# A change to a kernel

A Trainium2 kernel in Tile. Each change is traced through the code before it is run; then its result is given, and at the end why.

## The reference

~~~python
import numpy as np
import jax
import jax.numpy as jnp
def _softmax(x, axis=-1):
    return jax.nn.softmax(x, axis=axis)
def _gelu(x):
    return jax.nn.gelu(x, approximate=True)
def _silu(x):
    return jax.nn.silu(x)
def _sigmoid(x):
    return jax.nn.sigmoid(x)
def _layernorm(x, axis=-1, eps=1e-05):
    m = jnp.mean(x, axis=axis, keepdims=True)
    v = jnp.var(x, axis=axis, keepdims=True)
    return (x - m) / jnp.sqrt(v + eps)
def _scatter_add(tgt, idx, src, axis=0):
    return tgt.at[idx].add(src)
def _segment_sum(src, seg, n):
    return jax.ops.segment_sum(src, seg, n)
kernel_name = 'mk_adaln_ffn_d1_seqx_r4_50c2d7'
def setup_inputs(seed: int=0):
    np.random.seed(seed)
    _w = jnp.asarray
    def _rec_inputs():
        import jax
        import jax.numpy as jnp
        _rk = jax.random.key(seed)
        x = -1.394e-06 + 0.9999 * jax.random.normal(jax.random.fold_in(_rk, 1), (16, 256, 512), jnp.float32)
        _lenS = 256 - jax.random.randint(jax.random.fold_in(_rk, 7), (16,), 0, max(1, 256 // 4) + 1, jnp.int32)
        _lenS2 = 256 - jax.random.randint(jax.random.fold_in(_rk, 8), (16,), 0, max(1, 256 // 4) + 1, jnp.int32)
        cond_2048 = -0.00499425 + 1.0058 * jax.random.normal(jax.random.fold_in(_rk, 11), (16, 512), jnp.float32)
        return (x, cond_2048)
    x, cond_2048 = _rec_inputs()
    def _L0_cond_setup():
        import jax, jax.numpy as jnp
        import numpy as np
        B, T, D = (16, 128, 512)
        key = jax.random.key(seed)
        k0, k1, k2, k3 = jax.random.split(key, 4)
        scale = 1.0 / np.sqrt(D)
        return {'initial_state': jax.random.normal(k0, (B, D), jnp.float32), 'inputs': jax.random.normal(k1, (B, T, D), jnp.float32), 'W_ih': jax.random.normal(k2, (D, 3 * D), jnp.float32) * scale, 'W_hh': jax.random.normal(k3, (D, 3 * D), jnp.float32) * scale, 'b_ih': jnp.zeros((3 * D,), jnp.float32), 'b_hh': jnp.zeros((3 * D,), jnp.float32)}
    _L0_cond_all = _L0_cond_setup()
    _L0_cond_in = {k: v for k, v in _L0_cond_all.items() if k in ('W_ih', 'W_hh', 'b_ih', 'b_hh')}
    del _L0_cond_all
    def _L0_ffn_setup():
        import jax, jax.numpy as jnp
        import numpy as np
        NUM_EXPERTS = 16
        C = 1.0
        key = jax.random.key(seed)
        k1, k2, k3 = jax.random.split(key, 3)
        b, s, h = (4, 512, 512)
        return {'x': jax.random.normal(k1, (b, s, h), dtype=jnp.float32), 'router_w': jax.random.normal(k2, (h, NUM_EXPERTS), dtype=jnp.float32) * 0.02, 'router_b': jnp.zeros((NUM_EXPERTS,), dtype=jnp.float32), 'expert_w': jax.random.normal(k3, (h, h), dtype=jnp.float32) * 0.02, 'expert_b': jnp.zeros((h,), dtype=jnp.float32)}
    _L0_ffn_all = _L0_ffn_setup()
    _L0_ffn_in = {k: v for k, v in _L0_ffn_all.items() if k in ('router_w', 'router_b', 'expert_w', 'expert_b')}
    del _L0_ffn_all
    return {'x': x, 'cond_2048': cond_2048, 'L0_cond_W_ih': _L0_cond_in['W_ih'], 'L0_cond_W_hh': _L0_cond_in['W_hh'], 'L0_cond_b_ih': _L0_cond_in['b_ih'], 'L0_cond_b_hh': _L0_cond_in['b_hh'], 'L0_ffn_router_w': _L0_ffn_in['router_w'], 'L0_ffn_router_b': _L0_ffn_in['router_b'], 'L0_ffn_expert_w': _L0_ffn_in['expert_w'], 'L0_ffn_expert_b': _L0_ffn_in['expert_b']}
def reference(x, cond_2048, L0_cond_W_ih, L0_cond_W_hh, L0_cond_b_ih, L0_cond_b_hh, L0_ffn_router_w, L0_ffn_router_b, L0_ffn_expert_w, L0_ffn_expert_b):
    import jax
    import jax.numpy as jnp
    def _L0_cond_ref(initial_state, inputs, W_ih, W_hh, b_ih, b_hh):
        import jax, jax.numpy as jnp
        import numpy as np
        B, T, D = (16, 128, 512)
        def cell(h, x):
            gi = x @ W_ih + b_ih
            gh = h @ W_hh + b_hh
            i_r, i_z, i_n = jnp.split(gi, 3, axis=-1)
            h_r, h_z, h_n = jnp.split(gh, 3, axis=-1)
            r = jax.nn.sigmoid(i_r + h_r)
            z = jax.nn.sigmoid(i_z + h_z)
            n = jnp.tanh(i_n + r * h_n)
            h_new = (1.0 - z) * n + z * h
            return (h_new, h_new)
        xs = jnp.swapaxes(inputs, 0, 1)
        _, hs = jax.lax.scan(cell, initial_state, xs)
        return jnp.swapaxes(hs, 0, 1)
    def _L0_ffn_ref(x, router_w, router_b, expert_w, expert_b):
        import jax, jax.numpy as jnp
        import numpy as np
        NUM_EXPERTS = 16
        C = 1.0
        b, s, h = x.shape
        bs = b * s
        k = min(int(bs * C / NUM_EXPERTS), bs)
        xf = x.reshape(bs, h)
        logits = xf @ router_w + router_b
        S = jax.nn.softmax(logits, axis=-1)
        G, idx = jax.lax.top_k(S.T, k)
        tokens = xf[idx]
        out = jnp.einsum('ekh,hd->ekd', tokens, expert_w) + expert_b
        weighted = G[..., None] * out
        y = jnp.zeros((bs, h), dtype=x.dtype).at[idx.reshape(-1)].add(weighted.reshape(-1, h))
        return y.reshape(b, s, h)
    x = x + _L0_ffn_ref(_L0_cond_ref(cond_2048, x, L0_cond_W_ih, L0_cond_W_hh, L0_cond_b_ih, L0_cond_b_hh), L0_ffn_router_w, L0_ffn_router_b, L0_ffn_expert_w, L0_ffn_expert_b)
    return x
_drawn_inputs = setup_inputs
def setup_inputs(seed=0):
    import zlib
    import numpy as np
    out = dict(_drawn_inputs(seed))
    spreads = {'L0_cond_b_ih': (0.0, 0.8),
     'L0_cond_b_hh': (0.0, 0.8),
     'L0_ffn_router_b': (0.0, 0.8),
     'L0_ffn_expert_b': (0.0, 0.718)}
    factors = {'cond_2048': 8.0, 'L0_cond_W_hh': 4.561, 'L0_ffn_router_w': 3.627}
    for name, (base, spread) in spreads.items():
        noise = np.random.default_rng([zlib.crc32(name.encode()), seed]).standard_normal(out[name].shape)
        drawn = base * np.exp(spread * noise) if base else spread * noise
        out[name] = jnp.asarray(drawn.astype(out[name].dtype))
    for name, factor in factors.items():
        out[name] = (out[name] * factor).astype(out[name].dtype)
    return out
~~~

## The kernel

This version passes the check below. Parts that the changes do not touch are left out, as marked.

~~~python
from contextlib import ExitStack
import concourse.bass as bass
import concourse.tile as tile
from concourse import mybir
from concourse.masks import make_identity
from concourse._compat import with_exitstack
F32 = mybir.dt.float32
BF16 = mybir.dt.bfloat16
F16 = mybir.dt.float16
I32 = mybir.dt.int32
AF = mybir.ActivationFunctionType
ALU = mybir.AluOpType
AX = mybir.AxisListType
@with_exitstack
def kernel_body(
    ctx: ExitStack,
    tc: tile.TileContext,
    x: bass.AP,
    cond: bass.AP,
    w_ih: bass.AP,
    w_hh: bass.AP,
    b_ih: bass.AP,
# ... lines 23 to 28 left out
):
    nc = tc.nc
    B, T, D = x.shape
    E = router_w.shape[1]
    P = 128
    QD = 32
    KC = D // P
    TG = P // B
    NG = T // TG
    TOPK = min(B * T // E, B * T)
    const = ctx.enter_context(tc.tile_pool(name="const", bufs=1))
    xs = const.tile([P, NG, D], F32, name="xs")
    ht = const.tile([P, NG, KC, P], F32, name="ht")
    HD = D // 2
    ewr = const.tile([P, KC, E + D], F32, name="ewr")
    lg = const.tile([P, E, NG], F32, name="lg")
    eb = const.tile([P, D], F32, name="eb")
    tot = const.tile([P, NG], F32, name="tot")
    QG = NG * E // P
    GH = P // E
    ident = const.tile([P, P], F32, name="ident")
    same_f = const.tile([P, P], F32, name="same_f")
    same_h = const.tile([P, P], F16, name="same_h")
    row_of = const.tile([P, GH], F32, name="row_of")
    ones_b = const.tile([P, B], F32, name="ones_b")
    zero = const.tile([P, QD], BF16, name="zero")
    nc.gpsimd.memset(zero, 0.0)
    def make_masks():
        make_identity(nc, ident)
        nc.gpsimd.memset(ones_b, 1.0)
        shift = GH.bit_length() - 1
        at = xs[:, RING - 3, 0:3].bitcast(I32)
        nc.gpsimd.iota(at[:, 0:1], pattern=[[0, 1]], base=0, channel_multiplier=1)
        nc.vector.tensor_single_scalar(at[:, 1:2], at[:, 0:1], shift, ALU.logical_shift_right)
        nc.vector.tensor_single_scalar(at[:, 2:3], at[:, 0:1], GH - 1, ALU.bitwise_and)
        at_f = xs[:, RING - 2, 0:3]
        nc.vector.tensor_copy(at_f, at)
        to_i = xs[:, RING - 2, P : 3 * P].bitcast(I32).rearrange("p (o e h) -> p o e h", o=2, h=GH)
        nc.gpsimd.iota(to_i[:, 0, :, :], pattern=[[1, E], [0, GH]], base=0, channel_multiplier=0)
        nc.gpsimd.iota(to_i[:, 1, :, :], pattern=[[0, E], [1, GH]], base=0, channel_multiplier=0)
        to = xs[:, RING - 3, P : 3 * P].rearrange("p (o n) -> p o n", o=2)
        nc.vector.tensor_copy(to, to_i.rearrange("p o e h -> p o (e h)"))
        nc.vector.tensor_scalar(same_f, to[:, 0, :], at_f[:, 1:2], None, ALU.is_equal)
        nc.vector.tensor_copy(same_h, same_f)
        nc.vector.tensor_scalar(row_of, to[:, 1, 0:GH], at_f[:, 2:3], None, ALU.is_equal)
    def begin_sums(bank):
        n = bank.shape[-1]
        for j in range(KC):
            nc.tensor.matmul(
                bank[QD * j : QD * (j + 1)],
                zero,
                zero[:, 0:E].unsqueeze(1).to_broadcast([P, n // E, E]),
                start=True,
                stop=True,
                tile_position=(0, QD * j),
            )
    early_groups = list(range(16))
    late_groups = [g for g in range(NG) if g not in early_groups]
    AHEAD = 6
    RING = NG - 5
    def wide(g):
        return ht[:, g, :, :].rearrange("p k d -> p (k d)")
    ps_m = ctx.enter_context(tc.tile_pool(name="ps_m", bufs=2, space=bass.MemoryType.PSUM))
    def late_part(g, pe, k, cols):
        for j in range(KC):
            q = slice(QD * j, QD * (j + 1))
            nc.tensor.matmul(
                pe[q, cols],
                ht[:, g, k, q],
                ewr[:, k, E:][:, cols],
                start=False,
                stop=(k == KC - 1),
                tile_position=(0, QD * j),
                skip_group_check=True,
            )
    whole, halves_d = slice(0, D), [slice(0, HD), slice(HD, D)]
    quarters = [slice(P * i, P * (i + 1)) for i in range(KC)]
    late_items = [(g, whole) for g in late_groups[:-1]] + [(late_groups[-1], half) for half in halves_d]
    late = []
# ... lines 108 to 110 left out
    def late_begin(pool):
        g, cols = late_items[len(late_done) + len(late)]
        pe = pool.tile([P, D], F32, name="pe", tag="pe")
        nc.scalar.copy(pe[:, cols], eb[:, cols])
        late.append(pe)
    def late_parts():
        for i, (g, cols) in enumerate(late_items):
            pe = late[0]
            for k in range(KC):
                for part in [cols] if gated or cols != whole else quarters:
                    late_part(g, pe, k, part)
                    if k == KC - 1 and part.stop == cols.stop:
                        if i + 2 < len(late_items):
                            late_begin(ps_m if (i + 2) % 6 < 2 else late_pool[0])
                        late.pop(0)
                        late_done.append((g, cols))
# ... lines 127 to 133 left out
    def expert_for(n):
        for _ in range(n):
            next(parts, None)
    with (
        tc.tile_pool(name="wts", bufs=1) as wts,
        tc.tile_pool(name="xa", bufs=1) as xap,
        tc.tile_pool(name="xT", bufs=2) as xtp,
        tc.tile_pool(name="gates", bufs=1) as gp,
        tc.tile_pool(name="states", bufs=1) as sp,
        tc.tile_pool(name="ps_g", bufs=1, space=bass.MemoryType.PSUM) as ps_g,
    ):
        hs = sp.tile([P, KC, 2 * TG + 1, B], F32, name="hs")
        def slot(s):
            return 1 + (s - 1) % (2 * TG) if s else 0
        wih = wts.tile([P, KC, 3, D], F32, name="wih")
        whh = wts.tile([P, KC, 3, D], F32, name="whh")
        bias = wts.tile([P, 4, P], F32, name="bias")
# ... lines 151 to 153 left out
        rb = wts.tile([P, E], F32, name="rb")
        b_raw = xs[0:2, RING - 8 : RING - 5, :]
        b_n = xs[0:1, RING - 5, :]
        c0 = xs[:, RING - 4, 0:P]
        ones = wts.tile([2, QD], F32, name="ones")
        nc.vector.memset(ones, 1.0)
        r_bank, n_bank, z_bank, x_bank0, x_bank1, l_bank = banks = [
            ps_g.tile([P, D], F32, name=f"gates{i}") for i in range(6)
        ]
        rr, hn, zz = ([bank[:, P * i : P * (i + 1)] for i in range(2)] for bank in (r_bank, n_bank, z_bank))
        lgt = l_bank[:, 0:P]
        def quadrant(j, m=QD):
            return slice(QD * j, QD * j + m)
        def columns(ap, j):
            return ap.rearrange("p (c j i) -> p j c i", j=KC, i=QD)[:, j]
        def load_rows(dst, src, form):
            rows = src.rearrange(form, c=KC)
            for h in range(2):
                ks = slice(KC // 2 * h, KC // 2 * (h + 1))
                queues[h].dma_start(out=dst[:, ks, :], in_=rows[:, ks, :])
        xT = {}
        def load_xa(g, xa, j, qs):
            for o in range(2):
                q = QD * j + B * o
                qs[o].dma_start(
                    out=xa[q : q + B],
                    in_=x[:, g * TG + o : (g + 1) * TG : 2, j * P : (j + 1) * P],
                )
        def load_x(g, j, s):
            cols = slice(j * P, (j + 1) * P)
            nc.gpsimd.tensor_copy(xs[0:1, g, cols][:, 0:1], hs[0:1, 0, slot(s), 0:1])
            nc.sync.dma_start(out=xs[:, g, cols], in_=x[:, g * TG : (g + 1) * TG, cols])
        def new_xa():
            return xap.tile([P, TG // 2, P], F32, name="xa")
        def turn_x(g, xa, pairs=slice(0, TG // 2)):
            if g not in xT:
                xT[g] = xtp.tile([P, TG // 2, P], F32, name="xt")
            nc.vector.transpose(
                xT[g][:, pairs, :].rearrange("p q (c r) -> p q c r", c=KC),
                xa[:, pairs, :].rearrange("p q (i c) -> p q c i", c=KC),
            )
        queues = (nc.sync, nc.scalar)
        ET = mybir.EngineType
        xa0, xa1, xa2 = (xs[:, RING - 11 + i, :].rearrange("p (q d) -> p q d", d=P) for i in range(3))
        with tc.manual_schedule(engines={ET.SP, ET.Activation, ET.Pool}):
            def load_gates(dst, src, gates, form):
                for i, gate in gates:
                    load_rows(dst[:, :, i, :], src[:, gate * D : (gate + 1) * D], form)
            load_gates(wih, w_ih, [(0, 0), (1, 2)], "(p c) n -> p c n")
            for j in range(KC):
                load_xa(0, xa0, j, (queues[j // 2], queues[j // 2]))
            load_gates(wih, w_ih, [(2, 1)], "(p c) n -> p c n")
            load_gates(whh, w_hh, [(0, 0), (2, 2), (1, 1)], "(c p) n -> p c n")
            for dst, src in (
                (b_raw[0:1], b_ih.rearrange("(o g d) -> o g d", o=1, d=D)),
                (b_raw[1:2], b_hh.rearrange("(o g d) -> o g d", o=1, d=D)),
                (b_n, b_hh[2 * D :].rearrange("(o d) -> o d", o=1)),
            ):
                nc.gpsimd.dma_start(out=dst, in_=src)
            for j in range(KC):
                load_xa(1, xa1, j, (nc.gpsimd, nc.gpsimd))
            nc.gpsimd.memset(c0, 0.0)
            for j in range(KC):
                nc.gpsimd.dma_start(
                    out=c0[QD * j : QD * j + B, :].rearrange("b (c i) -> b c i", c=KC), in_=columns(cond, j)
                )
            for j in range(KC):
                load_xa(2, xa2, j, (nc.sync, nc.sync))
            nc.sync.dma_start(out=ewr[:, :, E:], in_=expert_w.rearrange("(c p) n -> p c n", c=KC))
            nc.sync.dma_start(out=ewr[:, :, 0:E], in_=router_w.rearrange("(c p) n -> p c n", c=KC))
            nc.gpsimd.dma_start(out=rb, in_=router_b.rearrange("(o e) -> o e", o=1).to_broadcast([P, E]))
            nc.sync.dma_start(out=eb, in_=expert_b.rearrange("(o d) -> o d", o=1).to_broadcast([P, D]))
        def biases(bank):
            for i, rows in enumerate((b_raw[:, 0, :], b_raw[0:1, 2, :], b_raw[:, 1, :], b_n)):
                for j in range(KC):
                    nc.tensor.matmul(
                        bank[quadrant(j), P * i : P * (i + 1)],
                        ones[0 : rows.shape[0]],
                        columns(rows, j),
                        start=(i == 0),
                        stop=True,
                        tile_position=(0, QD * j),
                        skip_group_check=True,
                    )
        turned = gp.tile([P, P], F32, name="nT")
        def of_step(ap, odd):
            return ap.rearrange("p (c q b) -> p c q b", q=2, b=B)[:, :, odd, :]
        def gather(g):
            n = TG - 1 if g == NG - 1 else TG
            at = slot(g * TG + 1)
            for k in range(KC):
                nc.gpsimd.tensor_copy(
                    ht[:, g, k, :].rearrange("p (b t) -> p b t", t=TG)[:, :, 0:n],
                    hs[:, k, at : at + n, :].rearrange("p t b -> p b t"),
                )
        def logits(pl, ks, groups=range(KC), t=slice(0, TG)):
            by_t = lambda ap: ap.rearrange("p (b t) -> p b t", t=TG)[:, :, t]
            for k in ks:
                for g in groups:
                    q = quadrant(g % KC, E)
                    n = slice(0, P) if t == slice(0, TG) else None
                    nc.tensor.matmul(
                        pl[q, n] if n else by_t(pl[q]),
                        ewr[:, k, 0:E],
                        ht[:, g, k, n] if n else by_t(ht[:, g, k, :]),
                        start=False,
                        stop=(k == KC - 1),
                        tile_position=(0, QD * (g % KC)),
                        skip_group_check=True,
                    )
        def last_logits(pl):
            j = KC - 1
            for k in range(KC):
                nc.tensor.matmul(
                    pl[quadrant(j, E)].rearrange("p (b t) -> p b t", t=TG)[:, :, TG - 1],
                    ewr[:, k, 0:E],
                    hs[:, k, slot(T), :],
                    start=False,
                    stop=(k == KC - 1),
                    tile_position=(0, QD * j),
                    skip_group_check=True,
                )
                if k == KC // 2 - 1:
                    expert_for(1)
        def less_max(h, pl):
            l = gp.tile([P, KC, QD], F32, name="l")
            nc.vector.transpose(l.rearrange("p c e -> p (c e)"), pl)
            nc.vector.tensor_tensor(
                l[:, :, 0:E], l[:, :, 0:E], rb.unsqueeze(1).to_broadcast([P, KC, E]), ALU.add
            )
            mx = gp.tile([P, KC], F32, name="mx")
            nc.vector.tensor_reduce(mx, l[:, :, 0:E], AX.X, ALU.max)
            nc.vector.tensor_tensor(
                lg[:, :, KC * h : KC * (h + 1)],
                l[:, :, 0:E].rearrange("p c e -> p e c"),
                mx.unsqueeze(1).to_broadcast([P, E, KC]),
                ALU.subtract,
            )
        def softmax(gs, stage):
            w = lg[:, :, gs]
            if stage == 0:
                nc.scalar.activation(w, w, AF.Exp)
            elif stage == 1:
                nc.vector.tensor_reduce(tot[:, gs], w.rearrange("p e g -> p g e"), AX.X, ALU.add)
            elif stage == 2:
                nc.vector.reciprocal(tot[:, gs], tot[:, gs])
            else:
                n = gs.stop - gs.start
                nc.vector.tensor_tensor(w, w, tot[:, gs].unsqueeze(1).to_broadcast([P, E, n]), ALU.mult)
        pes = {}
        def expert_begin(g):
            pes[g] = ps_m.tile([P, D], F32, name="pe", tag="pe")
            nc.scalar.copy(pes[g], eb)
        def expert(g, unit):
            quarter, k = divmod(unit, KC)
            at = P * quarter
            for j in range(KC):
                nc.tensor.matmul(
                    pes[g][quadrant(j), at : at + P],
                    ht[:, g, k, quadrant(j)],
                    ewr[:, k, E + P * quarter : E + P * (quarter + 1)],
                    start=False,
                    stop=(k == KC - 1),
                    tile_position=(0, QD * j),
                    skip_group_check=True,
                )
        def expert_done(g, half):
            d = slice(HD * half, HD * (half + 1))
            to = xs[:, RING - 1, :] if g == 0 else wide(g)
            nc.vector.tensor_copy(to[:, d], pes[g][:, d])
        def preset_first(p):
            nc.scalar.copy(rr[p % 2], ring[:, p % AHEAD, 0, :])
        def preset_rest(p):
            nc.scalar.copy(hn[p % 2], bias[:, 3, :])
            if p % (KC * TG // 2) == TG + 1:
                nc.scalar.copy(
                    lgt.rearrange("p (c e) -> p c e", e=QD),
                    zero.unsqueeze(1).to_broadcast([P, KC, QD]),
                )
            nc.scalar.copy(zz[p % 2], ring[:, p % AHEAD, 2, :])
        def x_part(p, k, bank, gates=slice(0, 3), start=True):
            g, pair = divmod(p, TG // 2)
            lhs = xT[g][:, pair, QD * k : QD * (k + 1)]
            at = slice(P * gates.start, P * gates.stop)
            for j in range(KC):
                nc.tensor.matmul(
                    bank[quadrant(j), at],
                    lhs,
                    columns(wih[:, k, gates, :].rearrange("p g d -> p (g d)"), j),
                    start=start and k == 0,
                    stop=(k == KC - 1),
                    tile_position=(0, QD * j),
                    skip_group_check=True,
                )
        def x_done(p, bank):
            nc.vector.tensor_tensor(
                ring[:, p % AHEAD, :, :], bank[:, 0 : 3 * P].rearrange("p (g d) -> p g d", d=P), bias[:, 0:3, :], ALU.add
            )
        def h_part(s, gate, ks):
            p, odd = divmod(s, 2)
            m = QD if odd else B
            dst, gate_ = {"r": (rr[p % 2], 0), "z": (zz[p % 2], 1), "n": (hn[p % 2], 2)}[gate]
            for k in ks:
                lhs = hs[:, k, slot(s) - odd : slot(s) + 1, :].rearrange("p t b -> p (t b)")
                for j in range(KC):
                    nc.tensor.matmul(
                        dst[quadrant(j, m)],
                        lhs,
                        columns(whh[:, k, gate_, :], j),
                        start=False,
                        stop=(k == KC - 1),
                        tile_position=(0, QD * j),
                        skip_group_check=True,
                    )
        idles = [ps_m.tile([P, D], F32, name="idle", tag="pe") for _ in range(2)]
        def keep_clock(n):
            for i in range(n):
                begin_sums(idles[i % 2])
        with tc.manual_schedule(engines={ET.PE, ET.Activation, ET.DVE}):
            for bank in banks:
                begin_sums(bank)
            keep_clock(12)
            held = (r_bank, n_bank, z_bank, x_bank0, x_bank1, l_bank)
            def x_gate(p, gate):
                for k in range(KC):
                    x_part(p, k, held[p], slice(gate, gate + 1), start=False)
            for pair in range(AHEAD):
                turn_x(pair // (TG // 2), (xa0, xa1)[pair // (TG // 2)], slice(pair % (TG // 2), pair % (TG // 2) + 1))
            for pairs, gate in (
                ((0, 1), 0), ((0, 1), 1), ((2, 3), 0), ((2, 3), 1), ((0, 1), 2), ((2, 3), 2),
            ):
                for p in pairs:
                    x_gate(p, gate)
                if pairs == (2, 3) and gate == 0:
                    b_bank = idles[0]
                    biases(b_bank)
                    nc.vector.tensor_copy(bias, b_bank.rearrange("p (g d) -> p g d", d=P))
                if gate == 2:
                    for p in pairs:
                        x_done(p, held[p])
            nc.vector.transpose(turned, c0)
            nc.vector.tensor_copy(hs[:, :, 0, :], of_step(turned, 0))
            preset_first(0)
            preset_rest(0)
            for p in (4, 5):
                for k in range(KC):
                    x_part(p, k, held[p], start=False)
                x_done(p, held[p])
            turn_x(1, xa1, slice(2, TG // 2))
        make_masks()
        xa_next = xa2
        first, second = range(KC // 2), range(KC // 2, KC)
        with tc.manual_schedule(engines={ET.PE, ET.Activation, ET.DVE, ET.Pool, ET.SP}):
            seen = gp.tile([1, 8], F32, name="seen")
            units = [(g, unit) for g in early_groups for unit in range(16)]
            n_units = len(units)
            done = []
            for s in range(T):
                p, odd = divmod(s, 2)
                g, c = divmod(s, TG)
                for ks in (first, second):
# ... lines 415 to 417 left out
                r = gp.tile([P, P], F32, name=f"r{odd}")
                nc.scalar.activation(r, rr[p % 2], AF.Sigmoid)
                if not odd and p < T // 2 - 1:
                    preset_first(p + 1)
                nc.vector.tensor_copy(seen[0:1, s % 8 : s % 8 + 1], r[0:1, 0:1])
                if g and c == 0:
                    gather(g - 1)
                x_for = p + AHEAD if p + AHEAD < T // 2 else None
                x_bank = (x_bank0, x_bank1)[p % 2]
                if x_for:
                    for k in second if odd else first:
                        x_part(x_for, k, x_bank)
                apart = g and g % KC == 0 and c < 2
                taken = done.pop(0) if done else None
                if apart:
                    logits(lgt, (2 * c, 2 * c + 1), range(g - KC, g))
                else:
                    due = (min(s, T - 2 * AHEAD) - TG + 1) * 6 // 7 + 6 * max(s - (T - 2 * AHEAD) + 1, 0)
                    while units and n_units - len(units) < due:
                        g_, unit = units.pop(0)
                        expert(g_, unit)
                        if unit == 15:
                            done += [(g_, 0), (g_, 1)]
                            break
                if s == T - 2:
                    logits(lgt, range(KC), range(NG - KC, NG - 1))
                if s == T - 1:
                    logits(lgt, range(KC), range(NG - 1, NG), slice(0, TG - 1))
                if s == T - 2:
                    begin_sums(x_bank0)
                    begin_sums(x_bank1)
                if s >= T - 2:
                    expert_for(4)
                halves = [
                    (half, slice(QD * ks[0], QD * (ks[-1] + 1)), slice(ks[0], ks[-1] + 1))
                    for half, ks in enumerate((first, second))
                ]
                t, nT, zT = (
                    [gp.tile([P, P // 2], F32, name=f"{name}{half}") for half in range(2)]
                    for name in (f"t{odd}", "nT", "zT")
                )
                u, v = (
                    [gp.tile([P, KC // 2, B], F32, name=f"{name}{half}") for half in range(2)]
                    for name in ("u", "v")
                )
                zs = gp.tile([P, P], F32, name=f"zs{odd}")
                for half, cols, ks in halves:
                    nc.vector.tensor_tensor(t[half], r[:, cols], hn[p % 2][:, cols], ALU.mult)
                for half, cols, ks in halves:
                    nc.vector.tensor_tensor(t[half], t[half], ring[:, p % AHEAD, 1, cols], ALU.add)
                for half, cols, ks in halves:
                    nc.scalar.activation(t[half], t[half], AF.Tanh)
                nc.scalar.activation(zs, zz[p % 2], AF.Sigmoid)
                if not odd and p < T // 2 - 1:
                    preset_rest(p + 1)
                def turn_n(half):
                    nc.vector.transpose(nT[half], t[half])
                def turn_z(half):
                    nc.vector.transpose(zT[half], zs[:, halves[half][1]])
                def less_n(half):
                    nc.vector.tensor_tensor(
                        u[half], hs[:, halves[half][2], slot(s), :], of_step(nT[half], odd), ALU.subtract
                    )
                def by_z(half):
                    nc.vector.tensor_tensor(v[half], u[half], of_step(zT[half], odd), ALU.mult)
                def plus_n(half):
                    nc.vector.tensor_tensor(
                        hs[:, halves[half][2], slot(s + 1), :], v[half], of_step(nT[half], odd), ALU.add
                    )
                for f, half in (
                    (turn_n, 0), (turn_n, 1), (less_n, 0), (turn_z, 0), (less_n, 1),
                    (by_z, 0), (plus_n, 0), (turn_z, 1), (by_z, 1), (plus_n, 1),
                ):
                    f(half)
                if odd and x_for:
                    x_done(x_for, x_bank)
                if s == 1:
                    turn_x(2, xa2)
                if apart and odd:
                    less_max(g // KC - 1, lgt)
                    if g == KC:
                        nc.gpsimd.tensor_copy(wide(0), xs[:, RING - 1, :])
                if taken:
                    expert_done(*taken)
                if units and units[0][1] == 0 and units[0][0] not in pes and s >= TG - 1:
                    expert_begin(units[0][0])
                gx, cx = divmod(s + 2 * AHEAD, TG)
                if cx == 3 and gx + 1 < NG:
                    turn_x(gx + 1, xa_next)
                if c >= KC:
                    if g < RING:
                        load_x(g, c - KC, s)
                if cx >= KC and gx + 2 < NG:
                    if cx == KC:
                        xa_next = new_xa()
                    j = cx - KC
                    nc.gpsimd.tensor_copy(xa_next[quadrant(j), 0, 0:1], hs[quadrant(j), 0, slot(s), 0:1])
                    load_xa(gx + 2, xa_next, j, (nc.sync, nc.sync))
                if s == T - 2:
                    gather(NG - 1)
                if s in (T - 3, T - 1):
                    late_begin(ps_m)
            last_logits(lgt)
            nc.vector.tensor_copy(
                ht[:, NG - 1, :, :].rearrange("p k (b t) -> p k b t", t=TG)[:, :, :, TG - 1], hs[:, :, slot(T), :]
            )
            for g in range(RING, NG):
                nc.sync.dma_start(out=xs[:, g, :], in_=x[:, g * TG : (g + 1) * TG, :])
            expert_for(6)
            old, new = slice(0, NG - KC), slice(NG - KC, NG)
            softmax(old, 0)
            less_max(NG // KC - 1, lgt)
            softmax(old, 1)
            softmax(new, 0)
# ... lines 532 to 536 left out
    with (
        tc.tile_pool(name="route", bufs=1) as rt,
        tc.tile_pool(name="work", bufs=2) as wk,
        tc.tile_pool(name="ps_s", bufs=1, space=bass.MemoryType.PSUM) as ps_s,
        tc.tile_pool(name="ps_n", bufs=1, space=bass.MemoryType.PSUM) as ps_n,
        tc.tile_pool(name="ps_e", bufs=4, space=bass.MemoryType.PSUM) as ps_e,
    ):
        late_pool.append(ps_e)
        sT = rt.tile([P, QG * P], F32, name="sT")
        ge = rt.tile([P, QG * P], BF16, name="ge")
        at_least = rt.tile([P, QG * P], F32, name="at_least")
        by_row = lambda ap: ap.rearrange("p (q b t) -> p b q t", q=QG, b=B)
        by_step = lambda ap: ap.rearrange("p b (q t) -> p b q t", q=QG)
        def count(at, name):
            cnt = wk.tile([P, 1], F16, name=name)
            with nc.allow_low_precision("whole numbers up to a row's length, exact in float16"):
                nc.vector.tensor_scalar(
                    ge, sT, at.bitcast(F32), None, ALU.is_ge, ALU.add, accum_out=cnt
                )
            return cnt
        def by_bits(known, high, low, counts, meanwhile):
            below = (1 << low) - 1
            cand = wk.tile([P, 1], I32, name="cand")
            nc.vector.memset(cand, known | 1 << high)
            for bit in range(high, low - 1, -1):
# ... lines 562 to 565 left out
                off = wk.tile([P, 1], I32, name="off")
                nc.vector.tensor_scalar(off, n, float(TOPK), float(1 << bit), ALU.is_lt, ALU.mult)
                nxt = wk.tile([P, 1], I32, name="cand")
# ... lines 569 to 577 left out
        def above(counts):
            n = counts.shape[-1]
            too_few = rt.tile([P, n], F32, name="too_few")
            nc.vector.tensor_copy(too_few, counts)
            nc.vector.scalar_tensor_tensor(too_few, too_few, float(TOPK), too_few, ALU.is_lt, ALU.mult)
            room = rt.tile([P, 1], F32, name="room")
            nc.vector.tensor_reduce(room, too_few, AX.X, ALU.max)
            nc.vector.tensor_scalar(room, room, -1.0, float(TOPK), ALU.mult, ALU.add)
            return room
        def sum_weights(q, pg):
            nc.tensor.matmul(pg[:, q, :], at_least[:, q * P : (q + 1) * P], row_of, start=True, stop=True)
        def gate_of(pg):
            gate = rt.tile([P, NG], F32, name="gate")
            nc.vector.tensor_copy(
                gate.rearrange("p (h q) -> p h q", q=QG), pg.rearrange("p q h -> p h q")
            )
            return gate
        def store(g, sums, gate, cols=whole):
            nc.vector.scalar_tensor_tensor(
                xs[:, g, cols], sums[:, cols], gate[:, g : g + 1], xs[:, g, cols], ALU.mult, ALU.add
            )
            nc.sync.dma_start(out=out[:, g * TG : (g + 1) * TG, cols], in_=xs[:, g, cols])
        HIGH, LOW, KNOWN = 27, 13, 3 << 28
        NTOP = 8
        flag = rt.tile([1, 1], I32, name="flag")
        order = rt.tile([P, NTOP], F32, name="order")
        for i in range(NTOP):
            nc.gpsimd.memset(order[:, i : i + 1], float(i + 1))
        with tc.manual_schedule(engines={ET.PE, ET.Activation, ET.DVE}):
            bank = ps_s.tile([P, D], F32, name="bank", tag="s")
# ... lines 608 to 610 left out
            ps_last = ps_n.tile([P, P], F32, name="ps_last", tag="n")
# ... lines 612 to 622 left out
            most = rt.tile([P, NTOP], F32, name="most")
            nc.vector.max(out=most, in_=at_least)
            spread = rt.tile([P, GH, NTOP], F32, name="spread")
# ... lines 626 to 632 left out
            all_most = ps_n.tile([P, GH * NTOP], F32, name="all_most", tag="n")
# ... lines 634 to 637 left out
            kth = rt.tile([P, 1], F32, name="kth")
# ... lines 639 to 650 left out
            for i, (g, cols) in enumerate(items):
# ... lines 652 to 654 left out
                if step == 1:
                    n = ps_n.tile([P, 1], F32, name="n", tag="n")
                    nc.tensor.matmul(n, same_h, cnt, start=True, stop=True)
                elif step == 2:
                    n_wrong = ps_n.tile([1, 1], F32, name="n_wrong", tag="n")
# ... lines 660 to 663 left out
                elif step == 1:
                    wrong = wk.tile([P, 1], F16, name="wrong")
# ... lines 666 to 669 left out
        with tc.If(again > 0):
            before_f = rt.tile([P, P], F32, name="before_f")
            of_row = rt.tile([P, 1], F32, name="of_row")
            steps = rt.tile([P, GH], F32, name="steps")
# ... lines 674 to 681 left out
            keep = rt.tile([P, B, QG * TG], F32, name="keep")
# ... lines 683 to 688 left out
            eq = rt.tile([P, B, QG * TG], F32, name="eq")
            nc.vector.tensor_scalar(by_step(eq), by_row(sT), kth, None, ALU.is_equal)
            rank = rt.tile([P, B, QG * TG], F32, name="rank")
# ... lines 692 to 699 left out
            row = rt.tile([P, B], F32, name="row")
            nc.vector.tensor_scalar(row, rank[:, :, QG * TG - 1], -1.0, None, ALU.mult)
            upto = rt.tile([P, B], F32, name="upto")
            nc.vector.tensor_tensor_scan(upto, ones_b, row, 0.0, ALU.mult, ALU.add)
            nc.vector.tensor_tensor(upto, upto, row, ALU.subtract)
            n_first = ps_n.tile([P, B], F32, name="n_first", tag="n")
# ... lines 706 to 709 left out
            last = rt.tile([P, B], F32, name="last")
# ... lines 711 to 720 left out
            for g in range(NG):
                sums = wide(g)
                if (g, 0) in late_sums:
                    sums = ps_e.tile([P, D], F32, name="pe", tag="pe")
# ... lines 725 to 728 left out
_INS = [
# ... lines 730 to 732 left out
_OUTS = [((16, 256, 512), "float32")]
def kernel(**inputs):
# ... lines 735 to 741 left out
    for name in _INS:
        a = _np.ascontiguousarray(inputs[name])
        arrays[f"in_{name}_dram"] = a
        args.append(nc.dram_tensor(f"in_{name}_dram", a.shape, _mybir.dt.from_np(a.dtype), kind="ExternalInput").ap())
    for i, (shape, dtype) in enumerate(_OUTS):
        dt = _mybir.dt.from_np(_np.dtype(dtype))
        args.append(nc.dram_tensor(f"out_{i}_dram", shape, dt, kind="ExternalOutput").ap())
# ... lines 749 to 754 left out
~~~

## The check

Each version is built for the chip and then run in the instruction-level simulator with its race detector on. The run must end, and the outputs must be finite and agree with the reference within bounds. A version can fail by a data race, a semaphore race, a deadlock, NaN or inf, wrong values, a read of memory that it has not written, or a refusal by the build. The simulator fills memory that was never written with NaN and refuses most reads of bytes that still belong to an earlier tile. Tile gives a tile its slot at its first write; tiles of one tag take their slots in the order in which the code first writes them, while other ready work may be reordered; a deadlock over slots is found when the kernel is built.

## Change 1, to the kernel above

~~~diff
--- before.py
+++ after.py
@@ -82,7 +82,7 @@
                 stop=True,
                 tile_position=(0, QD * j),
             )
-    early_groups = list(range(16))
+    early_groups = list(range(15))
     late_groups = [g for g in range(NG) if g not in early_groups]
     AHEAD = 6
     RING = NG - 5
@@ -194,31 +194,47 @@
             )
         queues = (nc.sync, nc.scalar)
         ET = mybir.EngineType
+        dummy = gp.tile([1, 1], F32, name="dummy")
         xa0, xa1, xa2 = (xs[:, RING - 11 + i, :].rearrange("p (q d) -> p q d", d=P) for i in range(3))
         with tc.manual_schedule(engines={ET.SP, ET.Activation, ET.Pool}):
             def load_gates(dst, src, gates, form):
                 for i, gate in gates:
                     load_rows(dst[:, :, i, :], src[:, gate * D : (gate + 1) * D], form)
-            load_gates(wih, w_ih, [(0, 0), (1, 2)], "(p c) n -> p c n")
+            def load_pair(g, xa, i, queue, j):
+                at = g * TG + 2 * i
+                queue.dma_start(
+                    out=xa[quadrant(j), i, :], in_=x[:, at : at + 2, j * P : (j + 1) * P].rearrange("b o d -> o b d")
+                )
+            def load_rest(g, xa, i, queue):
+                for j in range(KC):
+                    for o in range(2):
+                        q = QD * j + B * o
+                        queue.dma_start(
+                            out=xa[q : q + B, i:, :],
+                            in_=x[:, g * TG + 2 * i + o : (g + 1) * TG : 2, j * P : (j + 1) * P],
+                        )
             for j in range(KC):
-                load_xa(0, xa0, j, (queues[j // 2], queues[j // 2]))
-            load_gates(wih, w_ih, [(2, 1)], "(p c) n -> p c n")
-            load_gates(whh, w_hh, [(0, 0), (2, 2), (1, 1)], "(c p) n -> p c n")
+                load_pair(0, xa0, 0, queues[j % 2], j)
+            for dst, src, form in ((wih, w_ih, "(p c) n -> p c n"), (whh, w_hh, "(c p) n -> p c n")):
+                load_gates(dst, src, [(0, 0), (1, 2), (2, 1)] if dst is wih else [(0, 0), (2, 2), (1, 1)], form)
+            nc.scalar.activation(dummy, ones[0:1, 0:1], AF.Sigmoid)
+            load_rest(0, xa0, 1, nc.gpsimd)
             for dst, src in (
                 (b_raw[0:1], b_ih.rearrange("(o g d) -> o g d", o=1, d=D)),
                 (b_raw[1:2], b_hh.rearrange("(o g d) -> o g d", o=1, d=D)),
                 (b_n, b_hh[2 * D :].rearrange("(o d) -> o d", o=1)),
             ):
                 nc.gpsimd.dma_start(out=dst, in_=src)
-            for j in range(KC):
-                load_xa(1, xa1, j, (nc.gpsimd, nc.gpsimd))
             nc.gpsimd.memset(c0, 0.0)
             for j in range(KC):
                 nc.gpsimd.dma_start(
                     out=c0[QD * j : QD * j + B, :].rearrange("b (c i) -> b c i", c=KC), in_=columns(cond, j)
                 )
             for j in range(KC):
-                load_xa(2, xa2, j, (nc.sync, nc.sync))
+                load_pair(1, xa1, 0, nc.gpsimd, j)
+            load_rest(1, xa1, 1, nc.sync)
+            for j in range(KC):
+                load_xa(2, xa2, j, (nc.gpsimd, nc.gpsimd))
             nc.sync.dma_start(out=ewr[:, :, E:], in_=expert_w.rearrange("(c p) n -> p c n", c=KC))
             nc.sync.dma_start(out=ewr[:, :, 0:E], in_=router_w.rearrange("(c p) n -> p c n", c=KC))
             nc.gpsimd.dma_start(out=rb, in_=router_b.rearrange("(o e) -> o e", o=1).to_broadcast([P, E]))
@@ -230,7 +246,7 @@
                         bank[quadrant(j), P * i : P * (i + 1)],
                         ones[0 : rows.shape[0]],
                         columns(rows, j),
-                        start=(i == 0),
+                        start=False,
                         stop=True,
                         tile_position=(0, QD * j),
                         skip_group_check=True,
@@ -238,14 +254,13 @@
         turned = gp.tile([P, P], F32, name="nT")
         def of_step(ap, odd):
             return ap.rearrange("p (c q b) -> p c q b", q=2, b=B)[:, :, odd, :]
-        def gather(g):
+        def gather(g, k):
             n = TG - 1 if g == NG - 1 else TG
             at = slot(g * TG + 1)
-            for k in range(KC):
-                nc.gpsimd.tensor_copy(
-                    ht[:, g, k, :].rearrange("p (b t) -> p b t", t=TG)[:, :, 0:n],
-                    hs[:, k, at : at + n, :].rearrange("p t b -> p b t"),
-                )
+            nc.scalar.copy(
+                ht[:, g, k, :].rearrange("p (b t) -> p b t", t=TG)[:, :, 0:n],
+                hs[:, k, at : at + n, :].rearrange("p t b -> p b t"),
+            )
         def logits(pl, ks, groups=range(KC), t=slice(0, TG)):
             by_t = lambda ap: ap.rearrange("p (b t) -> p b t", t=TG)[:, :, t]
             for k in ks:
@@ -372,34 +387,39 @@
         with tc.manual_schedule(engines={ET.PE, ET.Activation, ET.DVE}):
             for bank in banks:
                 begin_sums(bank)
-            keep_clock(12)
-            held = (r_bank, n_bank, z_bank, x_bank0, x_bank1, l_bank)
-            def x_gate(p, gate):
-                for k in range(KC):
-                    x_part(p, k, held[p], slice(gate, gate + 1), start=False)
-            for pair in range(AHEAD):
-                turn_x(pair // (TG // 2), (xa0, xa1)[pair // (TG // 2)], slice(pair % (TG // 2), pair % (TG // 2) + 1))
-            for pairs, gate in (
-                ((0, 1), 0), ((0, 1), 1), ((2, 3), 0), ((2, 3), 1), ((0, 1), 2), ((2, 3), 2),
-            ):
-                for p in pairs:
-                    x_gate(p, gate)
-                if pairs == (2, 3) and gate == 0:
-                    b_bank = idles[0]
-                    biases(b_bank)
-                    nc.vector.tensor_copy(bias, b_bank.rearrange("p (g d) -> p g d", d=P))
-                if gate == 2:
-                    for p in pairs:
-                        x_done(p, held[p])
-            nc.vector.transpose(turned, c0)
-            nc.vector.tensor_copy(hs[:, :, 0, :], of_step(turned, 0))
-            preset_first(0)
-            preset_rest(0)
-            for p in (4, 5):
-                for k in range(KC):
-                    x_part(p, k, held[p], start=False)
+            keep_clock(20)
+            held = (r_bank, n_bank, z_bank, x_bank0, x_bank1)
+            def x_gates(p, *gates):
+                for gate in gates:
+                    for k in range(KC):
+                        x_part(p, k, held[p], slice(gate, gate + 1), start=False)
+            def turn_pair(p):
+                turn_x(p // (TG // 2), (xa0, xa1)[p // (TG // 2)], slice(p % (TG // 2), p % (TG // 2) + 1))
+            turn_pair(0)
+            x_gates(0, 0)
+            turn_pair(1)
+            turn_pair(2)
+            turn_pair(3)
+            x_gates(0, 1)
+            x_gates(1, 0, 1)
+            x_gates(0, 2)
+            x_gates(1, 2)
+            biases(l_bank)
+            nc.vector.tensor_copy(bias, l_bank.rearrange("p (g d) -> p g d", d=P))
+            x_done(0, held[0])
+            x_done(1, held[1])
+            for p in (2, 3):
+                x_gates(p, 0, 1, 2)
                 x_done(p, held[p])
-            turn_x(1, xa1, slice(2, TG // 2))
+                if p == 2:
+                    nc.vector.transpose(turned, c0)
+                    nc.vector.tensor_copy(hs[:, :, 0, :], of_step(turned, 0))
+                    preset_first(0)
+                    preset_rest(0)
+            turn_pair(4)
+            x_gates(4, 0, 1, 2)
+            x_done(4, held[4])
+            turn_x(1, xa1, slice(1, TG // 2))
         make_masks()
         xa_next = xa2
         first, second = range(KC // 2), range(KC // 2, KC)
@@ -420,25 +440,24 @@
                 if not odd and p < T // 2 - 1:
                     preset_first(p + 1)
                 nc.vector.tensor_copy(seen[0:1, s % 8 : s % 8 + 1], r[0:1, 0:1])
-                if g and c == 0:
-                    gather(g - 1)
                 x_for = p + AHEAD if p + AHEAD < T // 2 else None
                 x_bank = (x_bank0, x_bank1)[p % 2]
                 if x_for:
                     for k in second if odd else first:
                         x_part(x_for, k, x_bank)
-                apart = g and g % KC == 0 and c < 2
-                taken = done.pop(0) if done else None
+                if odd and s < TG:
+                    x_part(AHEAD - 1, s // 2, idles[0], start=False)
+                apart = g and g % KC == 0 and c in (KC, KC + 1)
+                taken = done.pop(0) if done and not (x_for and (odd or c in (0, 6))) else None
                 if apart:
-                    logits(lgt, (2 * c, 2 * c + 1), range(g - KC, g))
+                    logits(lgt, (2 * (c - KC), 2 * (c - KC) + 1), range(g - KC, g))
                 else:
-                    due = (min(s, T - 2 * AHEAD) - TG + 1) * 6 // 7 + 6 * max(s - (T - 2 * AHEAD) + 1, 0)
-                    while units and n_units - len(units) < due:
+                    due = (min(s, T - 2 * AHEAD) - TG - 2) * 180 // 234 + 6 * max(s - (T - 2 * AHEAD) + 1, 0)
+                    while units and n_units - len(units) < due and units[0][0] in pes:
                         g_, unit = units.pop(0)
                         expert(g_, unit)
                         if unit == 15:
                             done += [(g_, 0), (g_, 1)]
-                            break
                 if s == T - 2:
                     logits(lgt, range(KC), range(NG - KC, NG - 1))
                 if s == T - 1:
@@ -470,6 +489,8 @@
                 nc.scalar.activation(zs, zz[p % 2], AF.Sigmoid)
                 if not odd and p < T // 2 - 1:
                     preset_rest(p + 1)
+                if g and c < KC:
+                    gather(g - 1, c)
                 def turn_n(half):
                     nc.vector.transpose(nT[half], t[half])
                 def turn_z(half):
@@ -491,19 +512,23 @@
                     f(half)
                 if odd and x_for:
                     x_done(x_for, x_bank)
-                if s == 1:
-                    turn_x(2, xa2)
+                if s == TG - 1:
+                    x_done(AHEAD - 1, idles[0])
                 if apart and odd:
                     less_max(g // KC - 1, lgt)
                     if g == KC:
                         nc.gpsimd.tensor_copy(wide(0), xs[:, RING - 1, :])
                 if taken:
                     expert_done(*taken)
-                if units and units[0][1] == 0 and units[0][0] not in pes and s >= TG - 1:
-                    expert_begin(units[0][0])
+                if s >= TG and not done and len(pes) < len(early_groups):
+                    g_ = early_groups[len(pes)]
+                    if not units or units[0][0] not in pes or units[0] == (g_ - 1, 8) or units[0][0] == g_ - 1 and units[0][1] > 8:
+                        expert_begin(g_)
                 gx, cx = divmod(s + 2 * AHEAD, TG)
-                if cx == 3 and gx + 1 < NG:
-                    turn_x(gx + 1, xa_next)
+                if s in (2, 4):
+                    turn_x(2, xa2, slice(s - 2, s))
+                elif cx in (2, 4) and s and gx + 1 < NG:
+                    turn_x(gx + 1, xa_next, slice(cx - 2, cx))
                 if c >= KC:
                     if g < RING:
                         load_x(g, c - KC, s)
@@ -514,9 +539,11 @@
                     nc.gpsimd.tensor_copy(xa_next[quadrant(j), 0, 0:1], hs[quadrant(j), 0, slot(s), 0:1])
                     load_xa(gx + 2, xa_next, j, (nc.sync, nc.sync))
                 if s == T - 2:
-                    gather(NG - 1)
+                    for k in range(KC):
+                        gather(NG - 1, k)
                 if s in (T - 3, T - 1):
                     late_begin(ps_m)
+            assert not units and not done
             last_logits(lgt)
             nc.vector.tensor_copy(
                 ht[:, NG - 1, :, :].rearrange("p k (b t) -> p k b t", t=TG)[:, :, :, TG - 1], hs[:, :, slot(T), :]
~~~

### Trace

1. Hunks in order.
- `early_groups` becomes 0..14, so `late_groups` is 15..31 (17 groups) and `late_items` has 18 entries.
- `dummy`, a new [1,1] tile in `gp`.
- Loads: `load_pair`/`load_rest` fill `xa0`, `xa1` (in `xs`), and queues change.
- `biases`: `start=False`, now into `l_bank`.
- `gather(g, k)` moves from Pool to ScalarE, one k per call.
- Preamble: `keep_clock(20)`, five `held` banks; pair 5 moves to `idles[0]` in the loop.
- Loop: `logits` at c = 4, 5; new rules for `taken`, `due` and `expert_begin`; `turn_x` in halves.
- `assert not units and not done`.

Constants: NG=32, TG=8, KC=4, T=256, RING=27.

2. Loads. `load_pair` writes `xa[quadrant(j), i, :]`, [32,128], from [2,16,128] ordered "o b d". Row QD*j+16*o+b takes time 8g+2i+o, the layout that `load_xa` gives. The unequal ranks match `load_x`, which moves [16,8,128] into [128,128], so equal ranks are not needed here, and element count and order agree. `load_rest` with i=1 has `xa[q:q+B, 1:, :]`, three pairs, from times 2,4,6 or 3,5,7, also three. Pair 0 and pairs 1..3 together cover both tiles; `xa2` keeps `load_xa`. The partition is dim 0 of every SBUF side.

3. `dummy`. Its input `ones[0:1, 0:1]` is written by `nc.vector.memset(ones, 1.0)` earlier; nothing reads `dummy`. Growth is a few dozen bytes; `ring`'s line is left out, so no total can be formed.

4. Is the bias sum right without `start`? `begin_sums(bank)` runs on all `banks`, `l_bank` included: a zero product with `start=True` over 512 columns of each quadrant. The Trainium skill's PSUM page says such a matmul clears the bits of that bank and quadrant, then sets those of the columns it writes. The bias matmuls therefore add to zero. `l_bank` no longer holds pair 5. The later `lgt` zeroing comes at p=9 (s=16), after `bias` was copied out, and its bits remain set.

5. Preamble order. `held[0..3]` are r, n, z, x0, and pair 4 uses x1. `preset_first(0)` writes r_bank after `x_done(0)`; `preset_rest(0)` writes n_bank and z_bank after `x_done(1)` and `x_done(2)`, the latter preceding `if p == 2`. `turn_pair(4)` creates `xT[1]`, and `turn_x(1, xa1, slice(1, TG // 2))` fills the rest.

6. Pair 5. `x_part(AHEAD - 1, s // 2, idles[0], start=False)` runs at s=1,3,5,7 with k=0..3 on `xT[1]` pair 1. `idles[0]` was last zeroed at i=18 of `keep_clock`. `x_done(5, idles[0])` at s=7 writes `ring[5]`; its first reader is `preset_first(5)` at s=8. The next writer is `x_done(11)` at s=11, after that step's read. `expert_begin` waits for s>=8, so `pes[0]` follows the last idle access.

7. Does `xT` deadlock? With two slots, `xT[3]` reuses `xT[1]`'s slot. Its first write is at s=6 (s+12=18, gx=2, cx=2), yet `xT[1]` is still read at s=7 by pair 5's k=3. VectorE therefore stops at the s=6 `turn_x` until TensorE passes that matmul. Before it, TensorE needs `hs` slot 7, written by `plus_n` at s=6 ahead of `turn_x`; `hn` and `rr` reads of s=6, also ahead; `x_bank1`, freed by `x_done(7)` at s=3; and `xT[2]` pair 1, turned at s=2. No expert units run before s=12. ScalarE's presets at s=6 need nothing behind the stalled transpose. The wait ends and there is no cycle.

8. Other turns. `xT[2]` is turned at s=2 and 4; pair 8 is first used at s=4 and pair 10 at s=8. In the steady state the second half is turned at cx=4 before `new_xa()` in the same step, so `xa_next` still names the old tile, and the single `xa` slot is refilled after it. At s=0, cx=4 is excluded by `and s`.

9. `gather` on ScalarE. At s=8g+c it reads slots of group g-1; these are overwritten first at s=8g+8. Group 0 is complete at s=11 and unit 0 runs at s=12 (2*180//234=1). `logits` at c=4,5 follow the k=3 gather at c=3. Group 31 gathers at s=254 after `plus_n` wrote slot(255); `logits` reads it at s=255.

10. Could `expert_done` overwrite `ht[:, g]` before the later logits? Group 0 ends at s=31 (21*180//234=16) and goes to `xs[:, 26]`: s=32 (c=0) and 33 (odd) are blocked, s=34 takes half 0, s=36 half 1. The copy into `wide(0)` at s=37 follows both and the logits. Group 1 ends at 32 units, s=52, after s=37; group 4 near s=114, after s=69. Closed by those numbers.

11. `lgt` reuse: `less_max` at s=37, next zeroing at p=25 (s=48); last, s=229 against p=121 (s=240).

12. The assertion, run by hand. At s=239, 176 units are done and group 10 is queued; half 0 goes at 242, half 1 at 244. At s=243 n=179. s=244: due 186, next (11,10), `done` empty, so begin 12. s=245: 192, group 11 ends. 246, 247: its halves; at 247 next is (12,12), begin 13. 248: 210, group 12 ends. 249, 250: its halves; next (13,14), begin 14. 251: 228, group 13 ends. 252, 253: its halves; 253: 240, group 14 ends. 254, 255: its halves. Both lists are empty, so the assertion holds.

13. Slots of tag `pe`: `pes[12]` follows `expert_done(10, 1)` in s=244. `late_begin` at 253 follows `expert_done(13, 1)`, and at 255 follows `expert_done(14, 1)`, since `if taken` stands earlier in the step.

14. Late side: 18 items, the last at 16 and 17 in `ps_e` by (i)%6 = 4, 5. Group 15's `ht` is gathered by s=131, well before. The yields of `late_parts`, `late_sums` and the tail's `items` are left out and are not judged.

15. Weighing. No printed line yields a fault. The riskiest access is the `xT[1]` read at s=7 behind the `xT[3]` write at s=6; it is closed by `plus_n` preceding `turn_x` in step 6, so TensorE can go on. The forecast is that the version passes, with the hidden late-item lines as the remaining risk.

Verdict before the run: it passes the check (chance of passing: 80 in 100).

### Result

The version passed the check. It also gave the right result on a Trainium2 chip.

## Why change 1 passed

A near version gave wrong values:

~~~text
output 0 (16, 256, 512): relative error 2.905e-01 (under 2e-2 is asked for); farthest at (2, 115, 77): 28.119672775268555 for -0.632143497467041
~~~

From that version to this one:

~~~diff
--- before.py
+++ after.py
@@ -447,5 +447,5 @@
                         x_part(x_for, k, x_bank)
                 if odd and s < TG:
-                    x_part(AHEAD - 1, s // 2, idles[0])
+                    x_part(AHEAD - 1, s // 2, idles[0], start=False)
                 apart = g and g % KC == 0 and c in (KC, KC + 1)
                 taken = done.pop(0) if done and not (x_for and (odd or c in (0, 6))) else None
@@ -453,5 +453,5 @@
                     logits(lgt, (2 * (c - KC), 2 * (c - KC) + 1), range(g - KC, g))
                 else:
-                    due = (min(s, T - 2 * AHEAD) - TG - 2) * 168 // 226 + 6 * max(s - (T - 2 * AHEAD) + 1, 0)
+                    due = (min(s, T - 2 * AHEAD) - TG - 2) * 180 // 234 + 6 * max(s - (T - 2 * AHEAD) + 1, 0)
                     while units and n_units - len(units) < due and units[0][0] in pes:
                         g_, unit = units.pop(0)
@@ -544,4 +544,5 @@
                 if s in (T - 3, T - 1):
                     late_begin(ps_m)
+            assert not units and not done
             last_logits(lgt)
             nc.vector.tensor_copy(
~~~

The weakest place is the end of the step loop. `taken` pops one half per step, before the units run, so group 14's last unit must fall at s=253 or earlier. `180 // 234` puts `due` at 240 on s=253; s=254 and 255 then copy out both halves.

The near version's `168 // 226` gives 173+6=179 at s=244. Group 12 ends at s=249, group 13 begins at s=251 and ends at s=252, and its halves go at s=253 and 254. `expert_begin(14)` comes only at s=254. All 16 units of group 14 run at s=255, and `done` then holds `(14, 0)` and `(14, 1)` with no step left to pop them. `expert_done` never copies that sum, so `wide(14)` still holds the states in `ht`. The error's farthest point is time 115, and 115//8=14.

`assert not units and not done` now stops such a build. It is the code's own rule that decides: every queued half needs a later step. `start=False` was not run alone: by the PSUM page a `start=True` first matmul would clear and overwrite in that bank.

The trace in hindsight. The forecast was right. Step 12 decided it: it ran the drain to s=255 and found both lists empty, which the near version's fault confirms as the real risk. Its counts hold on recount: 186 at s=244, 240 at s=253. Step 13's slot order agrees. Step 15 ranked the `xT[1]` wait as the riskiest access, although the drain of step 12 was the tighter place, with no step to spare. The pass settles step 7's wait and the late-item lines that step 14 left unjudged, for this version.

To carry over. When a change retunes a schedule that queues work and drains one item per step, run the last dozen steps by hand and check that the queue is empty when the loop ends.
